# A change to a kernel

A Trainium2 kernel in raw Bass. Each change is traced through the code before it is run; then its result is given, and at the end why.

## The inputs

The reference program's inputs, by name, type and shape:

~~~text
x: float32 [32, 128, 128]
ctx_2048: float32 [32, 77, 256]
mask_BxS2_if0: int32 [32, 77]
g_xattn: float32 [2]
g_ffn: float32 [2]
L0_xattn_Wq: float32 [128, 1024]
L0_xattn_Wkv: float32 [256, 2048]
L0_xattn_null_kv: float32 [2, 64]
L0_xattn_Wout: float32 [1024, 128]
L0_xattn_ln_scale: float32 [128]
L0_xattn_ln_bias: float32 [128]
L0_ffn_w1: float32 [512, 128]
L0_ffn_conv_w: float32 [512, 1, 3]
L0_ffn_conv_b: float32 [512]
L0_ffn_w2: float32 [128, 512]
L1_xattn_W_in: float32 [128, 128]
L1_xattn_b_in: float32 [128]
L1_xattn_g_res: float32 [128]
L1_xattn_g_init: float32 [256]
L1_ffn_Wg: float32 [128, 8]
L1_ffn_W1: float32 [8, 128, 512]
L1_ffn_b1: float32 [8, 512]
L1_ffn_W2: float32 [8, 512, 128]
L1_ffn_b2: float32 [8, 128]
~~~

## The kernel

This version passes the check below. Parts that the changes do not touch are left out, as marked.

~~~python
from contextlib import ExitStack
import numpy as np
import concourse.bass as bass
from concourse import mybir
F32 = mybir.dt.float32
F32R = mybir.dt.float32r
BF16 = mybir.dt.bfloat16
I32 = mybir.dt.int32
U32 = mybir.dt.uint32
ALU = mybir.AluOpType
ACT = mybir.ActivationFunctionType
AX = mybir.AxisListType
MAGIC = 1.5 * 2.0**23
LN_EPS = 1e-5
XATTN_EPS = 1e-6
QUANT_FLOOR = 1e-5
PATCH_CLIP = 65536.0
def need(eng, sem, count):
    if isinstance(count, int) and count <= 0:
        return
    eng.wait_ge(sem, count)
def chain(eng, sem, count):
    done = [0]
    def link(ins, wait=need):
        done[0] += 1
        ins.then_inc(sem, 1)
        wait(eng, sem, count + done[0])
    return link
def build(nc, a, out):
    B, S, D = a["x"].shape
    J, C = a["ctx_2048"].shape[1:]
    INNER = a["L0_xattn_Wq"].shape[1]
    DH = a["L0_xattn_null_kv"].shape[1]
    H = INNER // DH
    F = a["L0_ffn_w1"].shape[0]
    E = a["L1_ffn_Wg"].shape[1]
    FF = a["L1_ffn_W1"].shape[2]
    assert S == 128 and D == 128 and C == 256 and DH == 64 and B % 4 == 0
    GB = 4
    NG = B // GB
    QH = H // 4
    JN = J + 1
    CC = C // 128
    FC = F // 128
    FFC = FF // 128
    SCALE = DH**-0.5
    CAP = B * S + 128
    TILES = 2 * B * S // 128 + E
    PADS = 2 * E
    DX = D + 1
    POWERS = 12
    CT_LAST = 4 * (NG - 2) + 3 + 8 + 1
# ... lines 53 to 57 left out
    with ctx:
        def sb(name, shape, dtype=F32):
            return ctx.enter_context(nc.sbuf_tensor(name, shape, dtype))
        def sem(name):
            return ctx.enter_context(nc.semaphore(name))
        x_res = sb("x_res", [128, B, D])
        G = sb("G", [128, 2, GB, H, JN])
# ... lines 65 to 76 left out
        before = sb("before", [128, 128], BF16)
# ... lines 78 to 108 left out
        V = sb("V", [JN, 2, H, DH + 1])
# ... lines 110 to 128 left out
        pick = sb("pick", [J, S])
        xs = sb("xs", [128, 2, 2, DX])
        result_row = sb("result_row", [128, B, 2])
        xsT = sb("xsT", [128, S])
# ... lines 133 to 153 left out
        row_f = sb("row_f", [128, 2])
        row_out = sb("row_out", [128, 4, 1], U32)
        pad_row = sb("pad_row", [1, E], I32)
        tile_no = sb("tile_no", [1, TILES])
        tile_at = sb("tile_at", [1, 2, TILES], I32)
        n_rows = sb("n_rows", [1, 4, E])
        best_all = sb("best_all", [128, B, 2])
# ... lines 161 to 163 left out
        def part(n):
            taken[0] += n
            assert taken[0] <= 2 * GB * H * JN
            return flat[:, taken[0] - n:taken[0]]
        wq = part(INNER)
        wk = part(CC * INNER).rearrange("p (c n) -> p c n", c=CC)
# ... lines 170 to 177 left out
        b2r = flat[:, 2 * E * FF:2 * E * FF + E * D].rearrange("p (e d) -> p e d", e=E)
        eW2 = flat[:, E * FF:2 * E * FF].rearrange("p (e c d) -> p e c d", e=E, c=FFC)
        wv = ffn[:, :, :].rearrange("p (c a) n -> p c (a n)", c=CC)
        eq = attnT[:, :, :, :].rearrange("p a c s -> p (a c s)")[:, 0:16 * J].bitcast(BF16).rearrange(
# ... lines 182 to 195 left out
        with ExitStack() as first:
            def weights(name, shape):
                return first.enter_context(nc.sbuf_tensor(name, shape, F32R))
# ... lines 199 to 201 left out
        eb1 = sb("eb1", [128, E, FF])
        xt = sb("xt", [128, 4, DX])
        xtT = sb("xtT", [128, 2, 128])
        hb = sb("hb", [128, 2, FF])
        hbT = sb("hbT", [128, 2, FFC, 128])
        ye = sb("ye", [128, 4, D])
        pads = sb("pads", [128, PADS, DX])
        yg = pads[:, :, :].rearrange("p t d -> p (t d)")[:, 0:4 * GB * D].rearrange("p (i b k d) -> p i b k d", i=2, b=GB, k=2)
        bank = [ctx.enter_context(nc.psum_tensor(f"bank{i}", [128, 512], F32)) for i in range(8)]
        SC, PT, AV, YH, GC, VO, T1, T2 = bank
        edge_d = nc.dram_tensor("edge_d", (B, S), F32, kind="Internal").ap()
        xe_d = nc.dram_tensor("xe_d", (E * CAP + 128 * E, DX), F32, kind="Internal").ap()
        ye_d = nc.dram_tensor("ye_d", (2 * B * S + 128 * PADS, D), F32, kind="Internal").ap()
        plug_d = nc.dram_tensor("plug_d", (B, S), BF16, kind="Internal").ap()
        ld_names = ["wq", "wk", "x0", "x1", "wv", "wout", "len", "small", "row", "edge", "plug_st", "plug", "moe"]
        ld = {n: sem(f"loaded_{n}") for n in ld_names}
        ld_rows = [sem(f"loaded_rows{i}") for i in range(2)]
        ld_patch = [sem(f"loaded_patch{i}") for i in range(2)]
        prep_pe = sem("prep_pe")
        prep_act = sem("prep_act")
        prep_dve = sem("prep_dve")
        prep_pool = sem("prep_pool")
        prep_chain = sem("prep_chain")
        prep_split = sem("prep_split")
        edge_ready = sem("edge_ready")
        plug_ready = sem("plug_ready")
        wsum_ready = sem("wsum_ready")
        wtap_ready = sem("wtap_ready")
        w2t_ready = sem("w2t_ready")
        gates_ready = sem("gates_ready")
        shift_ready = sem("shift_ready")
        main_ready = sem("main_ready")
        names = """s_done pT_done av_done oT_done G_done V_done xT_done conv_done qT_done w2_done hT_done
            T3_done L1_done T4_done gate_done dep_done cT_done y_done
            exp_ready oT_ready pT_ready G_ready xThi_ready T3_ready cThi_ready hT_ready tanh_ready qT_ready xsT_ready
            norm_ready sub_ready V_ready h1_ready h3_ready xTlo_ready cTlo_ready pick_ready conv_ready z_ready
            xq_ready x3_ready x4_ready xs_ready hp_ready dep_ready gate_taken y_taken x2_ready
            st1 st2 st3 st4 sty stc rs1 rs2 rs3 rs4 rsy rsc q_ready xb_ready cv_ready
            c_soft c_norm c_y c_st c_h2 c_conv c_gate c_pool1 c_pool2 c_pool3 c_pool4 c_pooly c_poolc
            g_exp stored c_moe moe_sum mask_ready pos_done pos_taken row_ready so_far_ready c_row
            scattered0 scattered1 n_done rows_known tiles_known padded xt_in0 xt_in1 xt_in2 xt_in3 xT_out xT_in
            h_out hb_in hbT_out hbT_in y_out ye_in ye_st0 ye_st1 ye_st2 ye_st3 pads_ready id_ready out_id got0 got1""".split()
        m = {n: sem(n) for n in names}
        raw_sem = [sem(f"raw_{n}") for n in ("y", "x", "x2", "x3", "x4", "c")]
        def valid(b, n=B):
            return not isinstance(b, int) or 0 <= b < n
        def apart(eng, sem, count):
            if isinstance(count, int) and count <= 0:
                return
            if not isinstance(count, int):
                at = counts[eng.engine]
                eng.reg_mov(at, count)
                count = at
            eng.wait_ge(main_ready, 1)
            eng.wait_ge(sem, count)
        def upto(n, last):
            return min(n, last) if isinstance(n, int) else n
        def back(b, q, k, d):
            return b + (q - d) // 4, (q - d) % 4, (k + (q - d) // 4) % 4
        def program(eng, slot):
            def group(g):
                for j in range(16):
                    slot(g, j // 4, j % 4, 4 * g + j // 4, 16 * g + j)
            for g in (-2, -1, 0, 1):
                group(g)
            with eng.Fori(2, NG - 1) as g:
                group(g)
            for g in (NG - 1, NG):
                group(g)
        counts = {e.engine: e.alloc_register(f"count_{i}") for i, e in enumerate((nc.vector, nc.gpsimd))}
        block = ctx.enter_context(nc.Block())
        SMALL = 17
        LEN_LOADS = 4
        NULL_LOADS = 4
        @block.sync
        def _(sp):
            kv = a["L0_xattn_Wkv"].rearrange("(c p) n -> p c n", p=128)
            sp.dma_start(rows[:, 0, :], a["ctx_2048"][0]).then_inc(ld_rows[0], 16)
            sp.dma_start(wq, a["L0_xattn_Wq"]).then_inc(ld["wq"], 16)
            sp.dma_start(wk, kv[:, :, 0:INNER]).then_inc(ld["wk"], 16)
            sp.dma_start(x_res[:, 0:8, :], a["x"][0:8].rearrange("b s d -> s b d")).then_inc(ld["x0"], 16)
            sp.dma_start(wv, kv[:, :, INNER:2 * INNER]).then_inc(ld["wv"], 16)
            sp.dma_start(x_res[:, 8:B, :], a["x"][8:B].rearrange("b s d -> s b d")).then_inc(ld["x1"], 16)
            sp.dma_start(w_out[:, :, :], a["L0_xattn_Wout"].rearrange("(c p) n -> p c n", p=128)).then_inc(ld["wout"], 16)
            nk = a["L0_xattn_null_kv"]
            sp.wait_ge(prep_pool, 2)
            for i in range(2):
                sp.dma_start(nullk[64 * i:64 * i + 64, i:i + 1], nk[0:1, :].rearrange("o d -> d o")).then_inc(ld["small"], 16)
                sp.dma_start(V[J:JN, i, :, 0:DH], nk[1:2, :].unsqueeze(1).broadcast_to([1, H, DH])).then_inc(ld["small"], 16)
            sp.wait_ge(edge_ready, 1)
            for i in range(4):
                sp.dma_start(edge_d[:, 32 * i:32 * i + 32], edge[B * i:B * i + B, :]).then_inc(ld["edge"], 16)
            sp.wait_ge(ld["edge"], 64)
            sp.dma_start(edges[:, :], edge_d).then_inc(ld["row"], 16)
            sp.wait_ge(plug_ready, 1)
            sp.dma_start(plug_d, plug[:, :]).then_inc(ld["plug_st"], 16)
            sp.wait_ge(ld["plug_st"], 16)
            sp.dma_start(plug_rows[:, :, :], plug_d.partition_broadcast(J)).then_inc(ld["plug"], 16)
            def slot(g, k, q, b, s):
                if q == 0:
                    if not isinstance(b, int) or 0 <= b + 9 < CT_LAST:
                        need(sp, m["cT_done"], b + 8)
                        sp.dma_start(rows[:, (k + 1) % 2, :], a["ctx_2048"][(b + 9) % B]).then_inc(ld_rows[(k + 1) % 2], 16)
                    if valid(b - 1):
                        need(sp, m["hp_ready"], b - 2)
                        sp.dma_start(patch[:, (k + 1) % 2, :], a["ctx_2048"][b - 1]).then_inc(ld_patch[(k + 1) % 2], 16)
            program(sp, slot)
            for i in range(2):
                sp.wait_ge(ld_rows[i], 16 * ((CT_LAST + 2 - i) // 2))
            sp.wait_ge(m["s_done"], 4 * B)
            sp.dma_start(eW1, a["L1_ffn_W1"].rearrange("e p f -> p e f")).then_inc(ld["moe"], 16)
            sp.dma_start(eW2, a["L1_ffn_W2"].rearrange("e (c p) d -> p e c d", p=128)).then_inc(ld["moe"], 16)
            sp.dma_start(b2r, a["L1_ffn_b2"].partition_broadcast(128)).then_inc(ld["moe"], 16)
            sp.wait_ge(m["G_done"], 16 * NG)
            sp.dma_start(eb1[:, :, :], a["L1_ffn_b1"].partition_broadcast(128)).then_inc(ld["moe"], 16)
            for i in range(2):
                sp.wait_ge(m[f"scattered{i}"], 16 * B)
            sp.wait_ge(m["pads_ready"], 2)
            sp.dma_start(xe_d[E * CAP:E * CAP + 128 * E, :].rearrange("(t p) d -> p t d", p=128), pads[:, E:PADS, :])\
                .then_inc(m["padded"], 16)
            sp.wait_ge(m["rows_known"], 1)
            for e in range(E):
                at = sp.value_load(pad_row[0:1, e:e + 1], min_val=0, max_val=E * CAP - 128)
                sp.dma_start(xe_d[bass.ds(at, 128), :], pads[:, e, :]).then_inc(m["padded"], 16)
            sp.wait_ge(m["tiles_known"], 1)
            sp.wait_ge(m["padded"], 16 * (E + 1))
            def load_tile(u, j):
                at = sp.value_load(tile_at[0:1, 0, bass.ds(4 * u + j, 1)], min_val=0, max_val=E * CAP + 128 * (E - 1))
                sp.dma_start(xt[:, j, :], xe_d[bass.ds(at, 128), :]).then_inc(m[f"xt_in{j}"], 16)
            for j in range(4):
                load_tile(0, j)
            with sp.Fori(1, TILES // 4) as u:
                for j in range(4):
                    sp.wait_ge(m["xT_out"], 4 * u - 3 + j)
                    sp.wait_ge(m["out_id"], 4 * u - 3 + j)
                    load_tile(u, j)
            out_v = out.rearrange("(t b) s d -> t s b d", b=GB)
            with sp.Fori(0, NG) as t:
                sp.wait_ge(m["moe_sum"], 2 * GB * (t + 1))
                sp.dma_start(out_v[t], x_res[:, bass.ds(GB * t, GB), :]).then_inc(m["stored"], 16)
            sp.wait_ge(m["stored"], 16 * NG)
        @block.gpsimd
        def _(pool):
# ... lines 345 to 380 left out
            def rstd(b, var, root, ready, sem_c, src, eps, stat):
                apart(pool, stat, b + 1)
                step = chain(pool, sem_c, b)
                step(pool.tensor_scalar(var[:, :], src, eps, None, ALU.add))
                pool.tensor_tensor(root[:, :], var[:, :], half[0:root.shape[0], :], ALU.pow).then_inc(ready, 1)
            def slot(g, k, q, b, s):
# ... lines 387 to 398 left out
                        pool.tensor_tensor(xb[:, :], x_res[:, b - 1, :], ln_shift[:, :], ALU.add)\
                            .then_inc(m["xb_ready"], 1)
                    if valid(b + 2):
                        grp = g + (k + 2) // 4
                        kk = (k + 2) % 4
                        need(pool, m["cThi_ready"], b + 3)
                        need(pool, m["cTlo_ready"], b + 3)
                        need(pool, m["V_done"], 4 * (b + 1))
                        for to, of in ((ctxv_hi, ctxT_hi), (ctxv_lo, ctxT_lo)):
                            pool.tensor_copy(to[:, k % 2, :, :], of[:, grp % 2, :, kk * J:kk * J + J].bitcast(F32))\
                                .then_inc(m["cv_ready"], 1)
                if q == 2:
                    if valid(b - 2):
                        need(pool, m["stc"], b - 1)
                        step = chain(pool, m["c_poolc"], 3 * (b - 2))
                        step(pool.tensor_tensor(msc[:, 0:1], mvc[:, 0:1], mvc[:, 0:1], ALU.mult))
                        step(pool.tensor_tensor(msc[:, 1:2], msc[:, 0:1], mvc[:, 1:2], ALU.add), apart)
                        step(pool.tensor_scalar(msc[:, 0:1], msc[:, 1:2], LN_EPS, None, ALU.add))
                        pool.tensor_tensor(rc[:, :], msc[:, 0:1], half[0:J, :], ALU.pow).then_inc(m["rsc"], 1)
                    if valid(b - 3):
                        apart(pool, m["st3"], b - 2)
                        step = chain(pool, m["c_pool3"], 5 * (b - 3))
                        step(pool.tensor_scalar(var3[:, :], mv3[:, 1:2], LN_EPS, None, ALU.add))
                        step(pool.tensor_tensor(ratio3[:, 0:1], var3[:, :], half[:, :], ALU.pow))
                        step(pool.tensor_tensor(ratio3[:, 1:2], ratio3[:, 0:1], ratio3[:, 0:1], ALU.mult), apart)
                        step(pool.tensor_scalar(ratio3[:, 2:3], ratio3[:, 1:2], mv3[:, 1:2], LN_EPS, ALU.mult, ALU.add))
                        step(pool.tensor_tensor(var3[:, :], ratio3[:, 2:3], half[:, :], ALU.pow))
                        pool.tensor_tensor(r3[:, :], var3[:, :], ratio3[:, 0:1], ALU.mult).then_inc(m["rs3"], 1)
                if q == 3 and valid(b - 4):
                    apart(pool, m["id_ready"], b - 3)
                    apart(pool, m["row_ready"], b - 3)
                    for i in range(2):
                        pool.indirect_dma_start(xe_d, bass.IndirectOffsetOnAxis(ap=row_now[:, k % 2, i:i + 1], axis=0),
                                                xs[:, k % 2, i, :], None).then_inc(m[f"scattered{k % 2}"], 16)
                if q == 3 and valid(b - 2):
                    apart(pool, m["z_ready"], b - 1)
                    need(pool, m["qT_done"], b - 2)
                    pool.tensor_scalar(q3[:, :], z3, -MAGIC, None, ALU.add).then_inc(m["q_ready"], 1)
            pool.wait_ge(ld["x0"], 16)
            pool.wait_ge(ld["x1"], 16)
            pool.wait_ge(shift_ready, 1)
            program(pool, slot)
            pool.wait_ge(m["V_done"], 4 * B)
            pool.wait_ge(m["G_done"], 16 * NG)
            pool.memset(pads[:, :, :], 0.0).then_inc(m["pads_ready"], 1)
            pool.wait_ge(m["pads_ready"], 1)
            pool.iota(pads[:, :, D], pattern=[[128, PADS]], base=2 * B * S, channel_multiplier=1,
                      allow_small_or_imprecise_dtypes=True).then_inc(m["pads_ready"], 1)
            def put(u, j):
                i = 4 * u + j
                apart(pool, m[f"xt_in{j}"], 16 * (u + 1))
                apart(pool, m[f"ye_st{j}"], 16 * u)
                pool.tensor_copy(row_out[:, j, :], xt[:, j, D:DX]).then_inc(m["out_id"], 1)
                apart(pool, m["ye_in"], i + 1)
                apart(pool, m["out_id"], i + 1)
                pool.indirect_dma_start(ye_d, bass.IndirectOffsetOnAxis(ap=row_out[:, j, :], axis=0), ye[:, j, :], None)\
                    .then_inc(m[f"ye_st{j}"], 16)
            for j in range(4):
                put(0, j)
            with pool.Fori(1, TILES // 4) as u:
                for j in range(4):
                    put(u, j)
            for j in range(4):
                pool.wait_ge(m[f"ye_st{j}"], 16 * (TILES // 4))
        JOBS = 21
        A_JOBS = range(6, 14)
        TAP_JOBS = range(17, 20)
        def a_job(n):
            r = (n - 6) % 4
            return (n - 6) // 4, 8 * (r // 2) + r % 2
        def low_parts(n):
            return sum(j in A_JOBS or j in TAP_JOBS for j in range(n))
        @block.tensor
        def _(pe):
            for n in range(JOBS):
                b8 = bank[n % 8]
                need(pe, prep_act, n - 7)
                need(pe, prep_dve, low_parts(max(n - 7, 0)))
                if n < 2:
                    if n == 0:
                        pe.wait_ge(prep_pool, 17)
                        pe.wait_ge(ld["wq"], 16)
                    for i in range(4):
                        mm = pe.transpose(b8[:, 128 * i:128 * i + 128], wq[:, 128 * (4 * n + i):128 * (4 * n + i) + 128], ident[:, :])
                elif n < 6:
                    if n == 2:
                        pe.wait_ge(ld["wk"], 16)
                    for i in range(4):
                        h2_, c = 2 * (n - 2) + i // 2, i % 2
                        mm = pe.transpose(b8[:, 128 * i:128 * i + 128], wk[:, c, 128 * h2_:128 * h2_ + 128], ident[:, :])
                elif n < 14:
                    if n == 6:
                        pe.wait_ge(prep_act, 6)
                    c, h0 = a_job(n)
                    r = 64 * (h0 % 2)
                    for i in range(4):
                        h = h0 + 2 * i
                        mm = pe.matmul(b8[:, 128 * i:128 * i + 128], wkT[r:r + 64, h // 2, 128 * c:128 * c + 128],
                                       wqT[r:r + 64, h // 2, :], start=True, stop=True)
                elif n == 14:
                    pe.wait_ge(ld["small"], 16 * SMALL)
                    for i in range(H // 2):
                        mm = pe.matmul(b8[:, 2 * i:2 * i + 2], wqT[:, i, :], nullk[:, :], start=True, stop=True)
# ... lines 502 to 506 left out
                elif n < 20:
                    if n == 17:
                        pe.wait_ge(wtap_ready, 3 * FC)
                    for i in range(FC):
                        mm = pe.transpose(b8[:, 128 * i:128 * i + 128], wtap[:, i, n - 17, :], ident[:, :])
                else:
                    pe.wait_ge(w2t_ready, 1)
                    for i in range(FC):
# ... lines 515 to 522 left out
            def split3(o, w_hi, w_lo, x_hi, x_lo, first, last):
                pe.matmul(o, w_lo, x_hi, start=first, stop=False)
                pe.matmul(o, w_hi, x_lo, start=False, stop=False)
                return pe.matmul(o, w_hi, x_hi, start=False, stop=last)
            def slot(g, k, q, b, s):
                if q == 3 and valid(b - 4):
# ... lines 529 to 609 left out
                if q == 1:
                    if valid(b - 4):
                        need(pe, m["xsT_ready"], b - 3)
                        pe.matmul(T2[:, 0:E], xsT[:, :], w_gate[:, :], start=True, stop=True).then_inc(m["gate_done"], 1)
                    if not isinstance(b, int) or 0 <= b + 8 < CT_LAST:
                        need(pe, ld_rows[k % 2], 16 * (2 * g + (k + 8) // 2 + 1))
                        need(pe, m["y_taken"], b - 1)
                        need(pe, m["hT_ready"], b + 1)
                        need(pe, m["cThi_ready"], b + 8)
                        need(pe, m["cTlo_ready"], b + 8)
                        for c in range(CC):
                            mm = pe.transpose(YH[:, J * c:J * c + J], rows[:, k % 2, 128 * c:128 * c + 128], ident[0:J, 0:J])
                        mm.then_inc(m["cT_done"], 1)
                if q == 2:
                    if valid(b - 2):
                        need(pe, m["xThi_ready"], b - 1)
                        need(pe, m["xTlo_ready"], b - 1)
                        for i in range(3):
                            mm = split3(T1[:, :], xqT_hi[:, i:i + S], xqT_lo[:, i:i + S], tap_hi[:, i, :], tap_lo[:, i, :],
                                        i == 0, i == 2)
                        mm.then_inc(m["conv_done"], 1)
                    if valid(b + 1):
                        need(pe, m["h1_ready"], b + 2)
                        need(pe, m["cThi_ready"], upto(b + 9, CT_LAST))
                        need(pe, m["cTlo_ready"], upto(b + 9, CT_LAST))
                        need(pe, m["y_taken"], b - 1)
                        pe.transpose(YH[:, 0:S], h1[:, :], ident[:, :]).then_inc(m["hT_done"], 1)
                    if valid(b - 3):
                        need(pe, m["h3_ready"], b - 2)
                        need(pe, m["gate_taken"], b - 3)
                        pe.transpose(T2[:, 0:S], h3[:, :], ident[:, :]).then_inc(m["T3_done"], 1)
                if q == 3 and valid(b - 1):
                    need(pe, m["oT_ready"], 4 * b)
                    need(pe, m["hT_ready"], upto(b + 2, B))
                    need(pe, m["y_taken"], b - 1)
                    for i in range(INNER // 128):
                        mm = pe.matmul(YH[:, 0:D], attnT[:, (k + 1) % 2, i, :], w_out[:, i, :],
                                       start=(i == 0), stop=(i == INNER // 128 - 1))
                    mm.then_inc(m["y_done"], 1)
                if valid(s - 3, 4 * B):
                    t = s - 3
                    bt, qt, kt = back(b, q, k, 3)
                    need(pe, m["norm_ready"], t + 1)
                    need(pe, m["oT_ready"], t)
                    need(pe, m["V_ready"], upto(s + 5, 4 * B))
                    for i in range(2):
                        mm = pe.transpose(VO[:, 256 + 128 * i:384 + 128 * i], attn[:, qt % 2, 128 * i:128 * i + 128], ident[:, :])
                    mm.then_inc(m["oT_done"], 1)
            program(pe, slot)
            pe.wait_ge(m["so_far_ready"], B)
            pe.wait_ge(m["pos_taken"], B)
            pe.matmul(AV[:, 264:264 + E], ones_bf[:, :], so_far[:, :], start=True, stop=True).then_inc(m["n_done"], 1)
            pe.wait_ge(ld["moe"], 64)
            pe.wait_ge(m["tiles_known"], 1)
            def transpose_rows(i, j):
                pe.wait_ge(m[f"xt_in{j % 4}"], 4 * (i - j % 4) + 16)
                need(pe, m["xT_in"], i - 1)
                pe.transpose(bank[j % 2][:, 0:128], xt[:, j % 4, 0:D], ident[:, :]).then_inc(m["xT_out"], 1)
            def tile(i, j, n=TILES):
                def expert(lag):
                    return pe.value_load(tile_at[0:1, 1, bass.ds(i - lag, 1)] if not isinstance(i, int)
                                         else tile_at[0:1, 1, i - lag:i - lag + 1], min_val=0, max_val=E - 1)
                if valid(i, n):
                    e = expert(0)
                    pe.wait_ge(m["xT_in"], i + 1)
                    need(pe, m["hb_in"], i - 1)
                    pe.matmul(bank[2 + j % 2][:, :], xtT[:, j % 2, :], eW1[:, e, :], start=True, stop=True)\
                        .then_inc(m["h_out"], 1)
                if valid(i + 1, n):
                    transpose_rows(i + 1, j + 1)
                if valid(i - 2, n):
                    w = eW2[:, expert(2), :, :]
                    pe.wait_ge(m["hbT_in"], i - 1)
                    need(pe, m["ye_in"], i - 3)
                    for c in range(FFC):
                        mm = pe.matmul(bank[6 + j % 2][:, 0:D], hbT[:, j % 2, c, :], w[:, c, :], start=(c == 0), stop=(c == FFC - 1))
                    mm.then_inc(m["y_out"], 1)
                if valid(i - 1, n):
                    pe.wait_ge(m["hb_in"], i)
                    need(pe, m["hbT_in"], i - 2)
                    for c in range(FFC):
                        mm = pe.transpose(bank[4 + (j + 1) % 2][:, 128 * c:128 * c + 128], hb[:, (j + 1) % 2, 128 * c:128 * c + 128], ident[:, :])
                    mm.then_inc(m["hbT_out"], 1)
            transpose_rows(0, 0)
            for j in range(4):
                tile(j, j)
            with pe.Fori(1, TILES // 4 - 1) as u:
                for j in range(4):
                    tile(4 * u + j, j)
            for j in range(6):
                tile(TILES - 4 + j, j)
        @block.scalar
        def _(act):
            for i in range(LEN_LOADS):
                act.dma_start(len_i[B * i:B * i + B, :], a["mask_BxS2_if0"]).then_inc(ld["len"], 16)
            n = NULL_LOADS
            for dst, src in (
                (w1, a["L0_ffn_w1"].rearrange("(c p) d -> p c d", p=128)),
                (w2, a["L0_ffn_w2"]),
                (gates[:, 0:2], a["g_xattn"].partition_broadcast(128)),
                (gates[:, 2:4], a["g_ffn"].partition_broadcast(128)),
                (w_in, a["L1_xattn_W_in"]),
                (w_gate[:, :], a["L1_ffn_Wg"]),
                (tap_gain[:, :, :], a["L0_ffn_conv_w"].rearrange("(c p) o t -> p c (o t)", p=128)),
                (conv_b[:, :], a["L0_ffn_conv_b"].partition_broadcast(128)),
                (ln_gain[:, :], a["L0_xattn_ln_scale"].partition_broadcast(128)),
                (ln_shift[:, :], a["L0_xattn_ln_bias"].partition_broadcast(128)),
                (b_in[:, :], a["L1_xattn_b_in"].partition_broadcast(J)),
                (g_init[:, :], a["L1_xattn_g_init"][0:D].partition_broadcast(J)),
                (g_res[:, :], a["L1_xattn_g_res"].rearrange("(p o) -> p o", o=1)),
            ):
                act.dma_start(dst, src).then_inc(ld["small"], 16)
                n += 1
            assert n == SMALL
            act.wait_ge(ld["small"], 16 * SMALL)
            act.activation(gates[:, :], gates[:, :], ACT.Tanh).then_inc(gates_ready, 1)
            for n in range(JOBS):
                b8 = bank[n % 8]
                act.wait_ge(prep_pe, n + 1)
                if n < 2:
                    ins = act.activation(wqT[:, 4 * n:4 * n + 4, :].rearrange("p h d -> p (h d)"), b8[:, :], ACT.Copy, scale=SCALE)
                elif n < 6:
# ... lines 732 to 741 left out
                elif n < 20:
                    ins = act.activation(tap_hi[:, n - 17, :], b8[:, :], ACT.Copy)
                else:
                    ins = act.activation(w2q[:, :, :].rearrange("p c d -> p (c d)"), b8[:, 0:256].bitcast(BF16), ACT.Copy)
                ins.then_inc(prep_act, 1)
# ... lines 747 to 750 left out
            def slot(g, k, q, b, s):
# ... lines 752 to 791 left out
                if valid(g + 1, NG):
# ... lines 793 to 796 left out
                    act.activation(G[:, (g + 1) % 2, :, h, 0:J], GC[:, 0:GB * J].rearrange("p (b j) -> p b j", b=GB), ACT.Copy)\
                        .then_inc(m["G_ready"], 1)
                if q == 1 and (not isinstance(b, int) or 0 <= b + 8 < CT_LAST):
                    need(act, m["cT_done"], b + 9)
                    need(act, m["G_done"], 16 * (g + 1))
# ... lines 802 to 816 left out
            def tile(i, j, n=TILES):
                if valid(i, n):
                    act.wait_ge(m["xT_out"], i + 1)
                    need(act, m["h_out"], i - 1)
                    act.activation(xtT[:, j % 2, :], bank[j % 2][:, 0:128], ACT.Copy).then_inc(m["xT_in"], 1)
                if valid(i - 2, n):
                    act.wait_ge(m["hbT_out"], i - 1)
                    need(act, m["y_out"], i - 3)
                    act.activation(hbT[:, j % 2, :, :].rearrange("p c t -> p (c t)"), bank[4 + j % 2][:, :], ACT.Relu)\
                        .then_inc(m["hbT_in"], 1)
# ... lines 827 to 833 left out
            for j in range(4):
                act.wait_ge(m[f"ye_st{j}"], 16 * (TILES // 4))
            y_v = ye_d[0:2 * B * S, :].rearrange("(t b p k) d -> t p b k d", b=GB, p=S, k=2)
            for i in range(2):
                act.dma_start(yg[:, i, :, :, :], y_v[i]).then_inc(m[f"got{i}"], 16)
            with act.Fori(1, NG // 2) as u:
                for i in range(2):
                    act.wait_ge(m["moe_sum"], 2 * GB * (2 * u + i - 1))
                    act.dma_start(yg[:, i, :, :, :], y_v[2 * u + i]).then_inc(m[f"got{i}"], 16)
        @block.vector
        def _(dve):
            step = chain(dve, prep_chain, 0)
# ... lines 846 to 896 left out
            def stats(b, src, raw, mv, ready, written=None):
                if written:
                    apart(dve, written, b + 1)
                dve.bn_stats(raw[:, :], src).then_inc(ready[0], 1)
                apart(dve, ready[0], b + 1)
                dve.bn_aggr(mv[:, :], raw[:, :]).then_inc(ready[1], 1)
            def norm_by(dst, src, mv, root):
                return dve.tensor_scalar(dst, src, mv[:, 0:1], root[:, 0:1], ALU.subtract, ALU.mult)
            def slot(g, k, q, b, s):
                if q == 0 and valid(b - 2):
# ... lines 907 to 948 left out
                if q == 1:
# ... lines 950 to 959 left out
                    if valid(b - 2):
                        apart(dve, ld_patch[k % 2], 16 * (2 * g + (k - 2) // 2 + 1))
                        dve.bn_stats(rawc[:, :], patch[:, k % 2, :]).then_inc(raw_sem[5], 1)
                        apart(dve, raw_sem[5], b - 1)
                        dve.bn_aggr(mvc[:, :], rawc[:, :]).then_inc(m["stc"], 1)
                        need(dve, m["rs2"], b - 1)
# ... lines 966 to 972 left out
                        dve.tensor_scalar(xq[:, :], z2[:, :], -MAGIC, qs2[:, 1:2], ALU.add, ALU.mult).then_inc(m["xq_ready"], 1)
                    if not isinstance(b, int) or 0 <= b + 8 < CT_LAST:
                        need(dve, m["cThi_ready"], b + 9)
                        dve.tensor_tensor(ctxT_lo[:, g % 2, :, k * J:k * J + J], YH[:, 0:CC * J].rearrange("p (c j) -> p c j", c=CC),
                                          ctxT_hi[:, g % 2, :, k * J:k * J + J].bitcast(F32), ALU.subtract).then_inc(m["cTlo_ready"], 1)
                if q == 2:
# ... lines 979 to 982 left out
                    if valid(b - 4):
                        apart(dve, m["gate_done"], b - 3)
                        dve.max(best[:, :], T2[:, 0:E]).then_inc(m["c_gate"], 1)
                        apart(dve, m["c_gate"], 3 * (b - 4) + 1)
                        dve.max_index(best_at[:, :], best[:, :], T2[:, 0:E]).then_inc(m["gate_taken"], 1)
                        dve.tensor_copy(best_all[:, b - 4, :], best[:, 0:2]).then_inc(m["c_gate"], 1)
# ... lines 989 to 1009 left out
                if q == 3:
                    if valid(b - 4):
# ... lines 1012 to 1018 left out
                        dve.tensor_reduce(row_f[:, :], row_pick[:, :, :], AX.X, ALU.add).then_inc(m["c_row"], 1)
                        apart(dve, m["c_row"], 3 * (b - 4) + 3)
                        dve.tensor_copy(row_now[:, k % 2, :], row_f[:, :]).then_inc(m["row_ready"], 1)
                    if valid(b - 3):
# ... lines 1023 to 1026 left out
                    if valid(b - 2):
                        need(dve, m["dep_done"], b - 1)
                        need(dve, m["L1_done"], b - 2)
                        dve.tensor_tensor(dep[:, :], T1[0:J, 0:D], b_in[:, :], ALU.add).then_inc(m["dep_ready"], 1)
                        need(dve, m["tanh_ready"], b - 1)
                        need(dve, m["q_ready"], b - 2)
                        step = chain(dve, m["c_conv"], 5 * (b - 2))
                        step(dve.scalar_tensor_tensor(act2, tanh_c, 1.0, conv, ALU.add, ALU.mult))
                        step(dve.tensor_reduce(qs3[:, 0:1], act2, AX.X, ALU.max, apply_absolute_value=True))
                        step(dve.tensor_scalar(qs3[:, 1:2], qs3[:, 0:1], 2 * QUANT_FLOOR, 1.0 / 127.0, ALU.max, ALU.mult))
                        step(dve.reciprocal(qs3[:, 2:3], qs3[:, 1:2]))
                        dve.tensor_scalar(z3, act2, qs3[:, 2:3], MAGIC, ALU.mult, ALU.add).then_inc(m["z_ready"], 1)
                        dve.tensor_scalar(back3[:, k % 2:k % 2 + 1], qs3[:, 1:2], w2_gain[:, :], None, ALU.mult)\
                            .then_inc(m["c_conv"], 1)
            program(dve, slot)
            n = [0]
            def row(ins):
                n[0] += 1
                ins.then_inc(m["c_moe"], 1)
                dve.wait_ge(m["c_moe"], n[0])
            row(dve.tensor_tensor(gp[:, 0, :], best_all[:, :, 1], best_all[:, :, 0], ALU.subtract))
            count, up, tiles, ends = (n_rows[:, i, :] for i in range(4))
            dve.wait_ge(m["n_done"], 1)
            row(dve.tensor_copy(count, AV[0:1, 264:264 + E]))
            dve.tensor_tensor(pad_row[:, :], n_rows[0:1, 0, :], first_row[0:1, :], ALU.add).then_inc(m["rows_known"], 1)
            row(dve.tensor_scalar(up, count, 1.0 / 128, 63.5 / 128, ALU.mult, ALU.add))
            row(dve.tensor_scalar(tiles, up, MAGIC, None, ALU.add))
            row(dve.tensor_scalar(tiles, tiles, -MAGIC, None, ALU.add))
            row(dve.tensor_tensor_scan(ends, tiles, zero_row[0:1, 0:E], 0.0, ALU.add, ALU.add))
            dve.wait_ge(m["q_ready"], B)
            dve.wait_ge(m["G_done"], 16 * NG)
            dve.wait_ge(m["V_done"], 4 * B)
            no_of = tile_no[:, :].unsqueeze(2).broadcast_to([1, TILES, E])
            row(dve.tensor_tensor(at_most, n_rows[0:1, 3, :].unsqueeze(1).broadcast_to([1, TILES, E]), no_of, ALU.is_le))
            row(dve.tensor_reduce(tile_f[:, 0, :], at_most, AX.X, ALU.add))
            row(dve.tensor_tensor(at_most_n, at_most, n_rows[0:1, 2, :].unsqueeze(1).broadcast_to([1, TILES, E]), ALU.mult))
            row(dve.tensor_reduce(tile_f[:, 1, :], at_most_n, AX.X, ALU.add))
            row(dve.tensor_tensor(tile_f[:, 2, :], tile_no[:, :], tile_f[:, 1, :], ALU.subtract))
            row(dve.tensor_scalar(tile_f[:, 3, :], tile_f[:, 0, :], float(CAP), None, ALU.mult))
            row(dve.scalar_tensor_tensor(tile_f[:, 4, :], tile_f[:, 2, :], 128.0, tile_f[:, 3, :], ALU.mult, ALU.add))
            row(dve.tensor_copy(tile_at[:, 0, :], tile_f[:, 4, :]))
            dve.tensor_scalar(tile_at[:, 1, :], tile_f[:, 0, :], float(E - 1), None, ALU.min).then_inc(m["tiles_known"], 1)
            dve.wait_ge(m["tiles_known"], 1)
            dve.wait_ge(m["g_exp"], 1)
            row(dve.tensor_scalar(gp[:, 2, :], gp[:, 1, :], 1.0, None, ALU.add))
            row(dve.reciprocal(gp[:, 3, :], gp[:, 2, :]))
            row(dve.tensor_scalar(gp[:, 3, :], gp[:, 3, :], gates[:, 3:4], None, ALU.mult))
            row(dve.tensor_tensor(gp[:, 4, :], gp[:, 1, :], gp[:, 3, :], ALU.mult))
            dve.wait_ge(ld["moe"], 64)
            def tile(i, j, n=TILES):
                def expert(lag):
                    return dve.value_load(tile_at[0:1, 1, bass.ds(i - lag, 1)] if not isinstance(i, int)
                                          else tile_at[0:1, 1, i - lag:i - lag + 1], min_val=0, max_val=E - 1)
                if valid(i, n):
                    e = expert(0)
                    dve.wait_ge(m["h_out"], i + 1)
                    need(dve, m["hbT_out"], i - 1)
                    dve.tensor_tensor(hb[:, j % 2, :], bank[2 + j % 2][:, :], eb1[:, e, :], ALU.add).then_inc(m["hb_in"], 1)
                if valid(i - 2, n):
                    e = expert(2)
                    dve.wait_ge(m["y_out"], i - 1)
                    if not isinstance(i, int) or i >= 6:
                        dve.wait_ge(m[f"ye_st{(j + 2) % 4}"], 4 * (i - 2 - (j + 2) % 4) if isinstance(i, int) else 4 * (i - j) + (-16 + 16 * (j // 2)))
                    dve.tensor_tensor(ye[:, (j + 2) % 4, :], bank[6 + j % 2][:, 0:D], b2r[:, e, :], ALU.add).then_inc(m["ye_in"], 1)
            for j in range(8):
                tile(j, j)
            with dve.Fori(2, TILES // 4) as u:
                for j in range(4):
                    tile(4 * u + j, j)
            for j in range(2):
                tile(TILES + j, j)
            def add(u, i):
                t = 2 * u + i
                dve.wait_ge(m[f"got{i}"], 16 * (u + 1))
                for kk in range(2):
                    for jb in range(GB):
                        x_at = x_res[:, GB * t + jb, :]
                        dve.scalar_tensor_tensor(x_at, yg[:, i, jb, kk, :], gp[:, 3 + kk, bass.ds(GB * t + jb, 1)],
                                                 x_at, ALU.mult, ALU.add).then_inc(m["moe_sum"], 1)
                    dve.wait_ge(m["moe_sum"], 2 * GB * t + GB * (kk + 1))
            with dve.Fori(0, NG // 2) as u:
                for i in range(2):
                    add(u, i)
_INS = ["x", "ctx_2048", "mask_BxS2_if0", "g_xattn", "g_ffn", "L0_xattn_Wq", "L0_xattn_Wkv", "L0_xattn_null_kv",
        "L0_xattn_Wout", "L0_xattn_ln_scale", "L0_xattn_ln_bias", "L0_ffn_w1", "L0_ffn_conv_w", "L0_ffn_conv_b",
        "L0_ffn_w2", "L1_xattn_W_in", "L1_xattn_b_in", "L1_xattn_g_res", "L1_xattn_g_init", "L1_ffn_Wg", "L1_ffn_W1",
        "L1_ffn_b1", "L1_ffn_W2", "L1_ffn_b2"]
def kernel(**inputs):
    import concourse.bacc as bacc
    from concourse.bass_utils import run_bass_kernel_spmd
    nc = bacc.Bacc("TRN2", target_bir_lowering=False, num_devices=1)
    arrays, handles = {}, {}
    for name in _INS:
        arr = np.ascontiguousarray(inputs[name])
        arrays[name] = arr
        handles[name] = nc.dram_tensor(name, arr.shape, mybir.dt.from_np(arr.dtype), kind="ExternalInput").ap()
    out = nc.dram_tensor("out", arrays["x"].shape, F32, kind="ExternalOutput").ap()
    build(nc, handles, out)
    r = run_bass_kernel_spmd(nc, [arrays], core_ids=[0])
    return r.results[0]["out"]
~~~

## The check

Each version is built for the chip and then run in the instruction-level simulator with its race detector on. The run must end, and the outputs must be finite and agree with the reference within bounds. A version can fail by a data race, a semaphore race, a deadlock, NaN or inf, wrong values, a read of memory that it has not written, or a refusal by the build. The simulator fills memory that was never written with NaN and refuses most reads of bytes that still belong to an earlier tile.

## Change 1, to the kernel above

~~~diff
--- before.py
+++ after.py
@@ -254,6 +254,13 @@
                 count = at
             eng.wait_ge(main_ready, 1)
             eng.wait_ge(sem, count)
+        def expert(eng, i, j):
+            at = tile_at[0:1, 1, i:i + 1] if isinstance(i, int) else tile_at[0:1, 1, bass.ds(i, 1)]
+            e = eng.value_load(at, min_val=0, max_val=E - 1)
+            eng.reg_mov(experts[eng.engine][j % 4], e)
+            return e
+        def expert_before(eng, j):
+            return eng.snap(experts[eng.engine][(j - 2) % 4], min_val=0, max_val=E - 1)
         def upto(n, last):
             return min(n, last) if isinstance(n, int) else n
         def back(b, q, k, d):
@@ -269,6 +276,8 @@
             for g in (NG - 1, NG):
                 group(g)
         counts = {e.engine: e.alloc_register(f"count_{i}") for i, e in enumerate((nc.vector, nc.gpsimd))}
+        experts = {e.engine: [e.alloc_register(f"expert_{i}_{j}") for j in range(4)]
+                   for i, e in enumerate((nc.vector, nc.tensor))}
         block = ctx.enter_context(nc.Block())
         SMALL = 17
         LEN_LOADS = 4
@@ -446,9 +455,6 @@
                       allow_small_or_imprecise_dtypes=True).then_inc(m["pads_ready"], 1)
             def put(u, j):
                 i = 4 * u + j
-                apart(pool, m[f"xt_in{j}"], 16 * (u + 1))
-                apart(pool, m[f"ye_st{j}"], 16 * u)
-                pool.tensor_copy(row_out[:, j, :], xt[:, j, D:DX]).then_inc(m["out_id"], 1)
                 apart(pool, m["ye_in"], i + 1)
                 apart(pool, m["out_id"], i + 1)
                 pool.indirect_dma_start(ye_d, bass.IndirectOffsetOnAxis(ap=row_out[:, j, :], axis=0), ye[:, j, :], None)\
@@ -666,11 +672,8 @@
                 need(pe, m["xT_in"], i - 1)
                 pe.transpose(bank[j % 2][:, 0:128], xt[:, j % 4, 0:D], ident[:, :]).then_inc(m["xT_out"], 1)
             def tile(i, j, n=TILES):
-                def expert(lag):
-                    return pe.value_load(tile_at[0:1, 1, bass.ds(i - lag, 1)] if not isinstance(i, int)
-                                         else tile_at[0:1, 1, i - lag:i - lag + 1], min_val=0, max_val=E - 1)
                 if valid(i, n):
-                    e = expert(0)
+                    e = expert(pe, i, j)
                     pe.wait_ge(m["xT_in"], i + 1)
                     need(pe, m["hb_in"], i - 1)
                     pe.matmul(bank[2 + j % 2][:, :], xtT[:, j % 2, :], eW1[:, e, :], start=True, stop=True)\
@@ -678,7 +681,7 @@
                 if valid(i + 1, n):
                     transpose_rows(i + 1, j + 1)
                 if valid(i - 2, n):
-                    w = eW2[:, expert(2), :, :]
+                    w = eW2[:, expert_before(pe, j), :, :]
                     pe.wait_ge(m["hbT_in"], i - 1)
                     need(pe, m["ye_in"], i - 3)
                     for c in range(FFC):
@@ -1074,16 +1077,15 @@
             row(dve.tensor_tensor(gp[:, 4, :], gp[:, 1, :], gp[:, 3, :], ALU.mult))
             dve.wait_ge(ld["moe"], 64)
             def tile(i, j, n=TILES):
-                def expert(lag):
-                    return dve.value_load(tile_at[0:1, 1, bass.ds(i - lag, 1)] if not isinstance(i, int)
-                                          else tile_at[0:1, 1, i - lag:i - lag + 1], min_val=0, max_val=E - 1)
                 if valid(i, n):
-                    e = expert(0)
+                    e = expert(dve, i, j)
                     dve.wait_ge(m["h_out"], i + 1)
                     need(dve, m["hbT_out"], i - 1)
                     dve.tensor_tensor(hb[:, j % 2, :], bank[2 + j % 2][:, :], eb1[:, e, :], ALU.add).then_inc(m["hb_in"], 1)
+                    need(dve, m[f"ye_st{j % 4}"], 4 * (i - j % 4))
+                    dve.tensor_copy(row_out[:, j % 4, :], xt[:, j % 4, D:DX]).then_inc(m["out_id"], 1)
                 if valid(i - 2, n):
-                    e = expert(2)
+                    e = expert_before(dve, j)
                     dve.wait_ge(m["y_out"], i - 1)
                     if not isinstance(i, int) or i >= 6:
                         dve.wait_ge(m[f"ye_st{(j + 2) % 4}"], 4 * (i - 2 - (j + 2) % 4) if isinstance(i, int) else 4 * (i - j) + (-16 + 16 * (j // 2)))
~~~

### Trace

1. The diff, hunk by hunk.
- Hunk 1 adds the shared helpers `expert(eng, i, j)`, which loads `tile_at[0:1, 1, i]` and moves it to `experts[eng.engine][j % 4]`, and `expert_before(eng, j)`, which snaps register `(j - 2) % 4`.
- Hunk 2 allocates four registers each on the vector and tensor engines.
- Hunk 3 removes from `put` the waits on `xt_in{j}` and `ye_st{j}`, and the Pool copy of the row number into `row_out` with its `out_id` increment.
- Hunks 4 and 5 make the TensorE `tile` use the helpers for `eW1` and `eW2`.
- Hunk 6 makes the VectorE `tile` use the helpers for `eb1` and `b2r`, and adds a wait on `ye_st{j % 4}` and the `row_out` copy with the `out_id` increment.

2. Registers on TensorE. Does `expert_before` name tile i-2 on every trip?
- The prologue runs i = j = 0..3. Tile 0 writes register 0 and tile 1 writes register 1. Tile 2 writes register 2 and snaps register (2-2)%4 = 0, tile 0's expert. Tile 3 snaps register 1.
- In the loop at u=1, tile 4 (j=0) writes register 0 and snaps register (-2)%4 = 2, tile 2's. Tile 5 snaps 3. Tile 6 snaps 0, just written by tile 4. Tile 7 snaps 1, tile 5's.
- The tail is `for j in range(6): tile(TILES - 4 + j, j)`. At j=0 it snaps 2, from the last loop trip. At j=4, i=TILES: the first branch is off, and `expert_before` snaps (4-2)%4 = 2, tile TILES-2. At j=5 it snaps 3, tile TILES-1.
- The registers hold the right tile throughout.

3. Registers on VectorE. The prologue is j = 0..7 with i = j. Tile 4 writes register 0 and reads 2. Tile 7 writes 3 and reads 1. The loop from u=2 has i = 4u+j: tile 8 reads register 2, tile 6's. The tail `tile(TILES + j, j)` for j=0,1 reads 2 and 3, which are tiles TILES-2 and TILES-1. `i` and `j` stay equal modulo 4.

4. Does a cached value go stale when a register is rewritten? `expert_before` takes `eng.snap(...)` afresh at every call, which is the form that turns a register into a value. The `e` used by the matmul and bias add is the `value_load` result itself, not the rewritten register. `experts` is defined before the blocks that call the helpers, and `eng.engine` is already the key by which `apart` finds `counts`. Each register is written in a prologue on its engine before any loop reads it. The bounds 0 and E-1 are kept, so slices of `eW2` and `b2r` remain within E. Eight long-lived registers are added, four per engine, while second memory loads disappear. The allocator's limit is not printed, so a small uncertainty remains here.

5. Who orders the new VectorE read of `xt[:, j % 4, D:DX]` after its DMA, now that `apart(pool, m[f"xt_in{j}"], ...)` is gone?
- The copy follows `dve.wait_ge(m["h_out"], i + 1)`.
- `h_out` reaches i+1 when matmul i completes. That matmul waited `xT_in >= i+1`.
- ScalarE raises `xT_in` after `act.wait_ge(m["xT_out"], i + 1)`.
- TensorE's transpose i waited `xt_in{i%4} >= 4*(i - i%4) + 16`. For i=0 this is 16, for i=5 it is 32 on `xt_in1`, and for i=8 it is 48 on `xt_in0`.
- The full DMA count precedes the read by a chain of completions. The column D is in the same DMA as columns 0..D-1.

6. Can the slot be reloaded while VectorE reads it? SP waits `out_id >= 4*u - 3 + j` before `load_tile(u, j)`. For tile 4 that is 1, raised by the copy of tile 0. For tile 9 it is 6, raised by the copy of tile 5. `out_id` now has VectorE as its only incrementer, once per tile in tile order, so count n means that copies 0..n-1 are done. The old increment went from Pool with the copy, so no second source is left.

7. Is `row_out` overwritten while a scatter still reads its indices? `need(dve, m[f"ye_st{j % 4}"], 4 * (i - j % 4))` gives 0 for i = 0..3, which is skipped. For i = 4..7 it is 16, and for i = 4u+j it is 16u. The scatter of tile i-4 is the u-th on that semaphore, so all 16u means that it has landed and its indices were read. The Trainium skill's page "DMA: Bandwidth & Descriptors" says that only the full increment means all data landed, and that two DMAs in flight on one semaphore can mix counts. The Pool wait that kept these apart went with hunk 3. Can two scatters on `ye_st0` overlap? Scatter 4 needs `out_id >= 5`, raised after VectorE saw `ye_st0 >= 16`. So at most one is in flight per semaphore, and the order passes through `out_id`.

8. Does Pool read `row_out` and `ye` after they are written? `put` still has `apart(pool, m["ye_in"], i + 1)` and `apart(pool, m["out_id"], i + 1)`. `ye` slot (j+2)%4 keeps its own wait: at i=6, tile 4 is written after `ye_st0 >= 16`. In the loop with j<2, the written tile is in group u-1 and the wait is 16u-16. Both hold.

9. Can the new VectorE wait close a cycle? VectorE at tile 4 waits `ye_st0 >= 16`. Scatter 0 needs `out_id >= 1` (tile 0) and `ye_in >= 1` (issued in VectorE tile 2). Both precede it.
- Tile 5 needs scatter 1, hence `ye_in >= 2` from tile 3. Tile 6 needs scatter 2, hence `ye_in >= 3` from tile 4. Tile 7 needs scatter 3, with `ye_in >= 4` from tile 5.
- In general tile i needs `ye_in >= i-3`, given in tile i-2. Pool handles scatters in the same order, and nothing in `put` waits for a later tile.

10. Does the moved `out_id` stall the loads? TensorE tile i transposes tile i+1, whose load needs `out_id >= i-2`, given by VectorE in tile i-3. That needs `h_out >= i-2`, from the matmul of tile i-3, and the scatter of tile i-7, whose bias add in VectorE tile i-5 needs `y_out >= i-6`, from TensorE tile i-5. All are earlier than TensorE's place. At i=3, the load of tile 4 needs `out_id >= 1` and `xT_out >= 1`. The last: the load of tile TILES-1 needs `out_id >= TILES-4`. No cycle is found.

11. Operand legality. VectorE `tensor_copy` reads one fp32 element per partition in SBUF and writes `row_out` U32 in SBUF, 4-byte at both ends. The row numbers are integers up to `2*B*S + 128*PADS`. The Trainium skill's page "VectorE: DVE Perf Modes" says integers are exact below 2^24 in its fp32 compute, and nothing printed suggests B or E near that. Neighbours on VectorE are the `hb` add before and the `ye` add after, neither touching `row_out` or the row column of `xt`.

12. Do later users lose an order? ScalarE loads `yg`, aliasing `pads`, after all `ye_st` counts. Each scatter implies `out_id`, then `h_out`, then `xt_in`, which SP issued only after `padded >= 16*(E+1)`, so reads of `pads` are complete. Final `ye_st` totals stay 16*(TILES//4).

13. Weighing: the riskiest new access is VectorE's read of `xt[:, j % 4, D:DX]` with no direct wait on its DMA. `dve.wait_ge(m["h_out"], i + 1)` closes it through matmul, ScalarE copy and transpose. The carried registers come next, closed by the modulo-4 runs, with only allocator behaviour unseen. The forecast is that the version passes.

Verdict before the run: it passes the check (chance of passing: 90 in 100).

### Result

The version passed the check.

## Why change 1 passed

A near version read memory that it had not written, or went out of bounds:

~~~text
RuntimeError: Attempt to read data for sbuf tensor xt (id: 134) accessed memory that's potentially conflicting with
  - A_lo (line 198, 
~~~

From that version to this one:

~~~diff
--- before.py
+++ after.py
@@ -1080,9 +1080,9 @@
                 if valid(i, n):
                     e = expert(dve, i, j)
-                    need(dve, m[f"ye_st{j % 4}"], 4 * (i - j % 4))
-                    dve.tensor_copy(row_out[:, j % 4, :], xt[:, j % 4, D:DX]).then_inc(m["out_id"], 1)
                     dve.wait_ge(m["h_out"], i + 1)
                     need(dve, m["hbT_out"], i - 1)
                     dve.tensor_tensor(hb[:, j % 2, :], bank[2 + j % 2][:, :], eb1[:, e, :], ALU.add).then_inc(m["hb_in"], 1)
+                    need(dve, m[f"ye_st{j % 4}"], 4 * (i - j % 4))
+                    dve.tensor_copy(row_out[:, j % 4, :], xt[:, j % 4, D:DX]).then_inc(m["out_id"], 1)
                 if valid(i - 2, n):
                     e = expert_before(dve, j)
~~~

The place most exposed is VectorE's new read `xt[:, j % 4, D:DX]`. The change removes `apart(pool, m[f"xt_in{j}"], 16 * (u + 1))` and gives VectorE no direct wait on the load.

The order now comes from `dve.wait_ge(m["h_out"], i + 1)`, which stands before the copy. Matmul i waited for `xT_in` at i + 1. ScalarE raised that after `xT_out` reached i + 1, and transpose i had waited for `4 * (i - j % 4) + 16` on `xt_in{j % 4}`. The row number is in the same DMA as the data. The rule comes from the code and a skill page: only the full count of 16 shows that a DMA has landed.

In the near version the copy precedes the `h_out` wait. For tile 0, `need` skips its `ye_st0` wait at count 0, and `ld["moe"]` covers only weights and biases. Nothing there orders the read after the load. The message names `xt` and says that the accessed memory potentially conflicts with `A_lo`, a tensor declared earlier. It names neither the tile nor the instruction; the copy of tile 0, before its rows arrive, is likely. Pool's removed copy waited for `xt_in{j}` directly.

On a chip. No chip run of this version is shown, and a pass in the simulator leaves that open.

The trace in hindsight. The forecast was right. Step 5 decided it: it asked what replaces the removed `xt_in` wait and followed `h_out`, `xT_in`, `xT_out` and `xt_in` back, with 16, 32 and 48 for tiles 0, 5 and 8, which recount correctly. Step 13 named the same read as the riskiest. Step 4 left the register limit open because the allocator is not printed; the build accepted the eight registers. Step 11 assumed row numbers below 2^24 without B and E; the pass shows no wrong value for the tested shapes.

To carry over. When a read of a DMA-loaded tile moves to another engine and its direct load wait is removed, follow the waits ahead of the new read back to that load's full count, for the first tile too, and check that they stand before the read in program order.
